# A change to a kernel

A Trainium2 kernel in raw Bass. Each change is traced through the code before it is run; then its result is given, and at the end why.

## The inputs

From the reference program:

~~~python
kernel_name = 'mk_macaron_d1_jaxref_r8_0dd04a'
~~~

The reference program's inputs, by name, type and shape:

~~~text
L0_attn_x: float32 [1, 2048, 128]
L0_attn_in_w: float32 [128, 512]
L0_attn_conv_w: float32 [256, 1, 4]
L0_attn_conv_b: float32 [256]
L0_attn_x_proj_w: float32 [256, 96]
L0_attn_dt_w: float32 [64, 256]
L0_attn_dt_b: float32 [256]
L0_attn_A_log: float32 [256, 16]
L0_attn_D: float32 [256]
L0_attn_out_w: float32 [256, 128]
L0_attn_norm_w: float32 [128]
L0_ffn_Wqkv: float32 [6, 128, 3072]
L0_ffn_q_scale: float32 [6, 64]
L0_ffn_k_scale: float32 [6, 64]
L0_ffn_Wo: float32 [6, 1024, 128]
L0_ffn_ln_g: float32 [6, 128]
L0_ffn_ln_b: float32 [6, 128]
L0_ffn_W1: float32 [6, 128, 682]
L0_ffn_b1: float32 [6, 682]
L0_ffn_W2: float32 [6, 341, 128]
L0_ffn_b2: float32 [6, 128]
~~~

## The kernel

This version passes the check below. Parts that the changes do not touch are left out, as marked.

~~~python
import numpy as np
import concourse.bass as bass
from concourse import mybir
from contextlib import ExitStack
F32 = mybir.dt.float32
F32R = mybir.dt.float32r
BF16 = mybir.dt.bfloat16
ALU = mybir.AluOpType
ACT = mybir.ActivationFunctionType
AX = mybir.AxisListType
L = 2048
D = 128
NT = 16
NL = 6
N = NT * NL
RAMP = 28
H = 16
UNITS = N // 4 + 1
# ... lines 19 to 22 left out
M_NW, M_CB, M_D, M_CW, M_AL = 0, 1, 3, 5, 13
NM = 45
def build(nc, xT, consts, wqk, wvo, w1, w2, lpar, qks, mpar, in_w, xp_w, dt_w, out_w, out):
    ctx = ExitStack()
    with ctx:
        def sb(name, shape, dt=F32):
            return ctx.enter_context(nc.sbuf_tensor(name, shape, dt))
        def sem(name):
            return ctx.enter_context(nc.semaphore("s_" + name))
        X = sb("X", [128, L])
        C = sb("C", [128, 512 + 1024 + 128])
        ident, onesd, centre, conv_m = (C[:, 128 * i:128 * i + 128] for i in range(4))
        tab0 = C[:, 512:1536]
        MK = sb("MK", [128, 128], BF16)
        LP = sb("LP", [128, NL * NP])
        QKS = sb("QKS", [128, 256])
        MP = sb("MP", [128, NM])
        TAB = sb("TAB", [128, 4, 4, 64])
        SS = sb("SS", [128, 2, 32])
        SL = sb("SL", [128, 2, 32])
        RN = sb("RN", [128, 2, 32])
        MX = sb("MX", [128, 2, 16])
        SM = sb("SM", [128, 2, 16])
        RI = sb("RI", [128, 2, 16])
# ... lines 47 to 52 stand in the diff
        MD = nc.dram_tensor("MD", (NL, 128, 2048), F32, kind="Internal").ap()
        EB = sb("EB", [128, 3])
        eps, lnb, eps2 = EB[:, 0:1], EB[:, 1:2], EB[:, 2:3]
        PS = ctx.enter_context(nc.psum_tensor("PS", [128, 4, 1024], F32))
        PSB = PS[:, :, :].rearrange("p s (h n) -> p (s h) n", h=2)
        top = [0]
        def take(n):
            top[0] += n
            assert top[0] <= 33762, top[0]
            return ARENA[:, top[0] - n:top[0]]
        def heads(ap, n=H):
            return ap.rearrange("p (h d) -> p h d", h=n)
        def bc(ap, n):
            return ap.unsqueeze(2).broadcast_to([128, ap.shape[1], n])
        def by_pairs(ap):
            return ap.rearrange("p (h t) -> p h t", h=8)
        def by_halves(ap):
            return ap.rearrange("p (s j k) -> p s j k", s=2, j=H)
        def tables(act):
            return act.add_instruction(mybir.InstLoadActFuncSet(
                name=nc.get_next_instruction_name(), act_func_set_id=EXP_LN, ins=[], outs=[]))
        A, B = take(L + 1), take(L + 1)
# ... lines 75 to 92 left out
        SXI, RSI = (SQ[:, 0:512], SQ[:, 512:1024], SQ[:, 0:512], SX), (T2[:, 0:512], T2[:, 512:1024], T2[:, 0:512], RS)
        top[0] = 0
        DB = [take(1024).rearrange("p (b t) -> p b t", b=2) for _ in range(2)]
        PR = [take(1024).rearrange("p (b t) -> p b t", b=2) for _ in range(2)]
# ... lines 97 to 99 left out
        MRS, MRH, HB = (take(L) for _ in range(3))
        XPW = take(192)
        assert top[0] <= 2 * (L + 1) + 6336
        top[0] = 2 * (L + 1) + 6336
        UC, RES, DL, DU = (take(2 * L).rearrange("p (c b t) -> p c b t", c=4, b=2) for _ in range(4))
        Y = DU
# ... lines 106 to 109 left out
        DTW, OTW, DG = MW[0:65, 0:256], MW[:, 256:512], MW[:, 512:768]
        top[0] = 28354
        INW, SQX = take(512), take(1536)
        top[0] = 15554
        XCM = take(L)
        HR, SEL = WH[:, 0:L], WL[:, 0:32]
        NA = MP[:, M_AL:M_AL + 32]
        PSF = PS[:, :, :].rearrange("p s n -> p (s n)")
        SXT, RST, XCT = SQ[:, 0:512], SQ[:, 512:1024], T2[:, 0:512]
        def unit_tiles(u):
            return range(4 * u, 4 * u + 4) if u < UNITS - 2 else range(2 * u + N - 2 * UNITS, 2 * u + N - 2 * UNITS + 2)
        def unit(u):
            if u < UNITS - 2:
                return 512 * (u % 4), 512, slice(0, 512)
            o = 256 * (u - UNITS + 2)
            return 1536 + o, 256, slice(o, o + 256)
        const0_in, tab_in, const_in, out_put = (sem(n) for n in ("const0_in", "tab_in", "const_in", "out_put"))
        x_in = [sem(f"x_in{c}") for c in range(4)]
        ws_in = [sem(f"ws_in{g}") for g in range(2)]
        vo_in, mv_done, mv_ev, mv_put, mv_in, qk_in = (sem(n) for n in (
            "vo_in", "mv_done", "mv_ev", "mv_put", "mv_in", "qk_in"))
# ... lines 131 to 138 stand in the diff
        w_hi, w_lo = ([sem(f"{n}{g}") for g in ("q", "k", "va", "vb")] for n in ("w_hi", "w_lo"))
        q_done, k_done, va_done, vb_done = sem("q_done"), sem("k_done"), sem("va_done"), sem("vb_done")
        q_sq, k_sq, q_rot, k_rot, q_add, k_add, q_ss, k_ss = (sem(a + b) for b in (
            "_sq", "_rot", "_add", "_ss") for a in "qk")
        ss_max, ss_ln, rn_done, q_nrm, k_nrm, va_ev, vb_ev = (sem(n) for n in (
            "ss_max", "ss_ln", "rn_done", "q_nrm", "k_nrm", "va_ev", "vb_ev"))
        qT_done, kT_done, PT_done = (sem(n + "_done") for n in ("qT", "kT", "PT"))
        qT_ev, kT_ev, PT_ev, o_ev = (sem(n + "_ev") for n in ("qT", "kT", "PT", "o"))
        car_done, car_ev = sem("car_done"), sem("car_ev")
        S_done, mx_done, sub_done, exp_done, sm_done, ri_done = (sem(n + "_done") for n in (
            "S", "mx", "sub", "exp", "sm", "ri"))
        p_nrm, pv_done, oT_done, res_done = (sem(n) for n in ("p_nrm", "pv_done", "oT_done", "res_done"))
# ... lines 151 to 159 stand in the diff
            "u", "g", "c0", "cv", "uc", "re", "xp", "xd", "xh", "xl"))
        m_dt, m_min, m_ex, m_sp, m_dl, m_du, m_dw = (sem("m_" + n) for n in (
            "dt", "min", "ex", "sp", "dl", "du", "dw"))
        m_bc, m_bev, m_cs, m_pr, m_dg, m_y, m_yd, m_out, m_done = (sem("m_" + n) for n in (
            "bc", "bev", "cs", "pr", "dg", "y", "yd", "out", "done"))
        m_da, m_db, m_sc = ([sem(f"m_{n}{b}") for b in range(2)] for n in ("da", "db", "sc"))
        def mean_in(pe, r, c):
            if r == 0:
                pe.wait_ge(x_in[c], 16)
            else:
                pe.wait_ge(m_done, c + 1)
                if c < 2:
                    pe.wait_ge(m_bev, 63 + c)
                elif c == 2:
                    pe.wait_ge(m_sc[0], 64)
                    pe.wait_ge(m_sc[1], 64)
            nc.tensor.matmul(PS[:, c, 0:512], centre, X[:, 512 * c:512 * c + 512], start=True, stop=True).then_inc(i_mu, 1)
        def var_in(pe, r, c):
            pe.wait_ge(i_sq, 4 * r + c + 1)
            nc.tensor.matmul(PS[:, c, 512:1024], onesd, SXI[c], start=True, stop=True).then_inc(i_var, 1)
        def tensor_stack(pe, r):
            n0, c0, l0 = N * r, UNITS * r, NL * r
            def after_tile(eng, sem, n):
                if n >= 0:
                    eng.wait_ge(sem, n0 + min(n, N - 1) + 1)
            def after_chunk(eng, sem, c):
                if c >= 0:
                    eng.wait_ge(sem, c0 + min(c, N // 4 - 1) + 1)
            def project(n, g, slot, done):
                x = slice(128 * (n % 12), 128 * (n % 12) + 128)
                for j in range(2):
# ... lines 191 to 194 left out
                    last = nc.tensor.matmul(o, XH[:, x], WH[:, s], start=False, stop=True)
                last.then_inc(done, 1)
            def keep_clock(k, bank):
                for _ in range(k):
                    nc.tensor.matmul(PSB[:, bank, 0:256], centre, X[:, 0:256], start=True, stop=True)
# ... lines 200 to 255 left out
            def merge_products(half):
                wv, wo = (VO0[:, 0:1024], VO0[:, 1024:2048]) if half < 2 else (WS[:, 0:1024], WS[:, 1024:2048])
                for g in range(4):
                    w = slice(512 * (half % 2) + 128 * g, 512 * (half % 2) + 128 * g + 128)
                    for u in range(2):
                        a, b = 64 * u, 64 * u + 64
                        last = nc.tensor.matmul(PS[:, 3, 512 * u + 128 * g:512 * u + 128 * g + 128], wv[a:b, w], wo[a:b, w],
                                                start=True, stop=True, skip_group_check=True)
                last.then_inc(mv_done, 1)
# ... lines 265 to 278 left out
            def transposes(slot, src, done):
                for j in range(8):
                    last = nc.tensor.transpose(PS[:, slot, 128 * j:128 * j + 128], src[:, 128 * j:128 * j + 128], ident)
                last.then_inc(done, 1)
# ... lines 283 to 292 left out
            def k_transpose(n):
# ... lines 294 to 303 left out
                if n % 4 == 2:
                    after_chunk(pe, res_done, (n - 3) // 4)
# ... lines 306 to 310 left out
            def carry(n):
# ... lines 312 to 314 left out
                if n == 0:
                    pe.wait_ge(pad_set, r + 1)
# ... lines 317 to 322 left out
            def score_tiles(n, pairs, slot=3):
                q, kt = heads(QT[n % 2], 8), by_pairs(KT[n % 2])
                for hp in pairs:
                    for win in range(4):
                        for par in range(2):
                            a, b, c = 64 * par, 64 * par + 64, 512 * par + 64 * hp
                            last = nc.tensor.matmul(
                                PS[32 * win:32 * win + 32, slot, c:c + 64], q[a:b, hp, 32 * win:32 * win + 32],
                                kt[a:b, hp, 32 * win:32 * win + 64], start=False, stop=True, skip_group_check=True)
                return last
# ... lines 333 to 341 left out
            def scores(n):
# ... lines 343 to 347 left out
                if n == 0:
                    pe.wait_ge(i_done, 4 * r + 4)
                    if r == 0:
                        pe.wait_ge(masks_set, 1)
# ... lines 352 to 368 left out
            def value_products(n, bank):
                for i in range(8):
                    for win in range(4):
                        k = win + i // 4 - 1
                        v = V3[(n - 1) % 3] if k < 0 else V3[n % 3] if k == 3 else V4[n % 2][:, 512 * k:512 * k + 512]
                        last = nc.tensor.matmul(
                            PSB[32 * win:32 * win + 32, bank, 0:128], PTS[:, 128 * i + 32 * win:128 * i + 32 * win + 32],
                            v[:, 128 * (i % 4):128 * (i % 4) + 128], start=i == 0, stop=i == 7, skip_group_check=True)
                last.then_inc(pv_done, 1)
            def values(n):
                if not 0 <= n < N:
                    return
                pe.wait_ge(PT_ev, n0 + n + 1)
                pe.wait_ge(v_in[n % 2], 256 * ((n0 + n) // 2 + 1))
                if n % 4 == 2:
                    pe.wait_ge(car_ev, n0 + n + 3)
                if n % 4 == 1:
                    after_chunk(pe, f_ln, (n - 5) // 4)
                value_products(n, 2)
            def out_products(u, bank):
                for i, n in enumerate(unit_tiles(u)):
                    last = nc.tensor.transpose(PSB[:, bank, 128 * i:128 * i + 128], OT4[:, 128 * (n % 4):128 * (n % 4) + 128], ident)
                last.then_inc(oT_done, 1)
            def out_transpose(x):
                if not 0 <= x < N or x % 4 != 3:
                    return
                pe.wait_ge(o_ev, n0 + x + 1)
                if r == 0 and (x + 3) % NT == 2:
# ... lines 397 to 403 stand in the diff
                    return
                c = x // 4
                pe.wait_ge(res_done, c0 + c + 1)
                pe.wait_ge(kT_ev, n0 + x + 4)
                centre_product(c, 3)
            def bias_products(n):
                if r == 1 or not 0 <= n < N or n % NT != 1:
                    return
                l = n // NT
                pe.wait_ge(w1_in, 16 * (l + 1))
                if l == 0:
                    pe.wait_ge(const_in, 32)
                pe.wait_ge(kT_ev, n + 1)
                for half in range(2):
                    for j, (f0, fn) in enumerate(CH):
                        f = slice(341 * half + f0, 341 * half + f0 + fn)
                        last = nc.tensor.matmul(PSB[0:fn, 3, 3 * half + j:3 * half + j + 1], W1[:, f],
                                                LP[:, l * NP + P_B:l * NP + P_B + 1], start=True, stop=True, skip_group_check=True)
                last.then_inc(b_mul, 1)
            def variance_product(u, bank):
                q0, w, x = unit(u)
                sq = SX if u < UNITS - 2 else SXT[:, x]
                nc.tensor.matmul(PSB[:, bank, 0:w], onesd, sq, start=True, stop=True).then_inc(f_var, 1)
            def ffn_variance(x):
# ... lines 428 to 430 left out
                pe.wait_ge(f_sq, c0 + c + 1)
                pe.wait_ge(kT_ev, n0 + x + 4)
                variance_product(c, 2)
            def up_products(u, j, bank):
                (f0, fn), (q0, w, x) = CH[j], unit(u)
                for half in range(2):
                    o = PSF[0:fn, 512 * bank + w * half:512 * bank + w * half + w]
                    f = slice(341 * half + f0, 341 * half + f0 + fn)
                    nc.tensor.matmul(o, W1L[:, f], XNH[:, x], start=True, stop=False, skip_group_check=True)
                    nc.tensor.matmul(o, W1H[:, f], XNL[:, x], start=False, stop=False, skip_group_check=True)
                    last = nc.tensor.matmul(o, W1H[:, f], XNH[:, x], start=False, stop=True, skip_group_check=True)
                last.then_inc(f_hg[j], 1)
            def ffn_up0(x):
# ... lines 444 to 446 left out
                pe.wait_ge(f_lo, c0 + c + 1)
# ... lines 448 to 450 left out
            def ffn_up1(x):
# ... lines 452 to 454 left out
                pe.wait_ge(f_lo, c0 + c + 1)
# ... lines 456 to 458 left out
            def ffn_up2(x):
# ... lines 460 to 462 left out
                pe.wait_ge(f_lo, c0 + c + 1)
# ... lines 464 to 466 left out
            def down_products(u, bank):
                q0, w, x = unit(u)
                if u >= UNITS - 2:
                    pe.wait_ge(x_half, 5 * r + u - 4 * (NL - 1) + 1)
                    nc.tensor.matmul(PSB[:, bank, 0:w], ident, X[:, q0:q0 + w], start=True, stop=False)
                for j, (f0, fn) in enumerate(CH):
                    h = HG[0:fn, 512 * j + x.start:512 * j + x.stop]
                    if u >= UNITS - 2:
                        pe.wait_ge(f_h[j], c0 + u + 1)
                    last = nc.tensor.matmul(PSB[:, bank, 0:w], W2[u // 4 % 2 if u < UNITS - 1 else 1][0:fn, 128 * j:128 * j + 128],
                                            h, start=j == 0 and u < UNITS - 2, stop=j == 2)
                last.then_inc(f_y, 1)
            def ffn_down(x):
# ... lines 480 to 482 left out
                for j in range(3):
                    pe.wait_ge(f_h[j], c0 + c + 1)
# ... lines 485 to 489 left out
            def finish_tiles():
                def tile(sem, n):
                    pe.wait_ge(sem, n0 + n + 1)
                def units(sem, u):
                    pe.wait_ge(sem, c0 + u + 1)
                u = UNITS - 3
# ... lines 496 to 534 left out
                units(res_done, u + 1)
# ... lines 536 to 549 left out
                units(res_done, u + 2)
# ... lines 551 to 628 left out
        def accumulate(pe, k):
# ... lines 630 to 635 left out
            for b in range(2):
                last = nc.tensor.matmul(PSB[:, 6 + b, :], ident, PR[k % 2][:, b, :], start=n == 0, stop=n == 15,
                                        skip_group_check=True)
            last.then_inc(m_y, 1)
# ... lines 640 to 642 left out
        def norm_mean(pe, c, bank):
            nc.tensor.matmul(PSB[:, bank, :], centre, X[:, 512 * c:512 * c + 512], start=True, stop=True).then_inc(m_mu, 1)
# ... lines 645 to 648 left out
        def tensor_mamba(pe):
# ... lines 650 to 671 left out
            def x_project(c):
                pe.wait_ge(m_uc, c + 1)
                pe.wait_ge(m_re, c + 1)
                for b in range(2):
                    last = nc.tensor.matmul(PSB[0:96, 4 + c, :], XPW[:, 96 * b:96 * b + 96], UC[:, c, b, :],
                                            start=b == 0, stop=b == 1)
                last.then_inc(m_xp, 1)
            def delta(c):
# ... lines 680 to 683 left out
                for b in range(2):
                    last = nc.tensor.matmul(PSB[:, 2 * c + b, :], DTW[:, 128 * b:128 * b + 128], HB[0:65, chunks[c]],
                                            start=True, stop=True)
                last.then_inc(m_dt, 1)
            gate_in(0)
            x_project(0)
            gate_in(1)
            gate_in(2)
            x_project(1)
            gate_in(3)
            x_project(2)
            pe.wait_ge(m_one, 1)
            delta(0)
            x_project(3)
            for c in range(1, 4):
                delta(c)
            def spread(k):
                h, n, pair = k // 16, k % 16, 2 * (k % 2)
                if k >= 2:
                    pe.wait_ge(m_bev, k - 1)
                    if k == 2:
# ... lines 705 to 711 stand in the diff
                last.then_inc(m_bc, 1)
            def spare_products(n):
                for _ in range(n):
                    nc.tensor.matmul(PSB[:, 6, 0:256], centre, X[:, 0:256], start=True, stop=True)
            spread(0)
            spread(1)
            for k in range(63):
                h = k // 16 - 1
                finish = 0 <= h and k % 16 == 5
                if finish:
                    pe.wait_ge(m_bev, k + 1)
                    mamba_out(pe, h, 2)
                    accumulate(pe, k - 1)
                    pe.wait_ge(m_done, h + 1)
                if k == 0:
                    pe.wait_ge(m_dl, 4)
                    pe.wait_ge(m_xs, 1)
                    spare_products(10)
# ... lines 730 to 740 left out
        def mamba_out(pe, c, bank):
            pe.wait_ge(m_yd, 2 * c + 2)
            for b in range(2):
                last = nc.tensor.matmul(PSB[:, bank, :], OTW[:, 128 * b:128 * b + 128], Y[:, c, b, :],
                                        start=b == 0, stop=b == 1)
            last.then_inc(m_out, 1)
        def scalar_stack(act, r):
            n0, c0, l0 = N * r, UNITS * r, NL * r
# ... lines 749 to 753 left out
            def rsqrt_in(c):
# ... lines 755 to 759 left out
                act.activation(RSI[c], RSI[c], ACT.Exp, scale=-0.5).then_inc(i_rs, 1)
            def high_input(k):
                x, q0 = slice(512 * (k % 3), 512 * (k % 3) + 512), 512 * (k % 4)
                if k < 4:
                    act.wait_ge(i_done, 4 * r + k + 1)
                else:
                    act.wait_ge(f_done, c0 + k - 3)
# ... lines 767 to 771 left out
                act.activation(XH[:, x], A[:, q0:q0 + 512], ACT.Copy).then_inc(x_hi, 1)
# ... lines 773 to 775 left out
            def high_weights(l, g):
                s = slice(1024 * g, 1024 * g + 1024)
                if g < 2:
# ... lines 779 to 781 left out
                    act.activation(WH[:, s], WS[:, s], ACT.Copy).then_inc(w_hi[g], 1)
# ... lines 783 to 790 left out
                act.activation(WH[:, s], MS[:, 1024 * (g - 2):1024 * (g - 2) + 1024], ACT.Copy).then_inc(w_hi[g], 1)
            def keep_merged(n):
# ... lines 793 to 798 left out
                act.activation(MS[:, 1024 * t:1024 * t + 1024], PS[:, 3, :], ACT.Copy).then_inc(mv_ev, 1)
# ... lines 800 to 813 left out
            def split_up(l):
                act.wait_ge(w1_in, 16 * (l0 + l + 1))
                if l:
                    for j in range(3):
                        act.wait_ge(f_hg[j], c0 + 4 * l)
                if r == 0 and l == 0:
                    act.wait_ge(const_in, 32)
                act.activation(W1H[:, :], W1, ACT.Copy, scale=LP[:, l * NP + P_G:l * NP + P_G + 1]).then_inc(w1_hi, 1)
# ... lines 822 to 843 left out
            def inverse_norms(n):
# ... lines 845 to 852 left out
                act.activation(RN[:, n % 2, :], SL[:, n % 2, :], ACT.Exp, scale=-0.5, bias=lnb).then_inc(rn_done, 1)
            def v_evacuate_low(n, slot=2):
# ... lines 855 to 859 left out
                act.activation(VT[n % 2][:, 0:1024], PS[:, slot, :], ACT.Copy).then_inc(va_ev, 1)
                if n == 0:
                    v_evacuate_high(0, 1)
            def v_evacuate_high(n, slot=3):
# ... lines 864 to 868 left out
                act.activation(VT[n % 2][:, 1024:2048], PS[:, slot, :], ACT.Copy).then_inc(vb_ev, 1)
            def q_evacuate(n, slot=2):
# ... lines 871 to 875 left out
                act.activation(QT[n % 2], PS[:, slot, :], ACT.Copy).then_inc(qT_ev, 1)
            def k_evacuate(n, slot=1):
# ... lines 878 to 884 left out
                act.activation(by_pairs(KT[n % 2])[:, :, 32:160], by_pairs(PS[:, slot, :]), ACT.Copy).then_inc(kT_ev, 1)
            def carry_evacuate(n):
# ... lines 887 to 891 left out
                if n % 4 == 0:
                    act.wait_ge(car_done, (n0 + n) // 4 + 1)
                    act.activation(dst, by_pairs(PSB[:, 2 if n else 5, 0:256]), ACT.Copy).then_inc(car_ev, 1)
                else:
                    act.wait_ge(kT_ev, n0 + n)
                    act.activation(dst, prev, ACT.Copy).then_inc(car_ev, 1)
            def exponentials(n):
                if not 0 <= n < N:
                    return
                act.wait_ge(sub_done, n0 + n + 1)
                if n >= 1:
                    act.wait_ge(PT_done, n0 + n)
                else:
                    act.wait_ge(q_add, n0 + 2)
                act.activation(by_halves(P), SB.rearrange("p (j s k) -> p s j k", j=H, s=2), ACT.Exp,
                               scale=8.0).then_inc(exp_done, 1)
            def p_evacuate(n, slot=2):
                if not 0 <= n < N:
                    return
                act.wait_ge(PT_done, n0 + n + 1)
                if n >= 1:
                    act.wait_ge(pv_done, n0 + n)
                act.activation(PTS, PS[:, slot, :], ACT.Copy).then_inc(PT_ev, 1)
            def o_evacuate(n, bank=2):
                if not 0 <= n < N:
                    return
                act.wait_ge(pv_done, n0 + n + 1)
# ... lines 919 to 924 stand in the diff
                if u >= UNITS - 2:
                    act.wait_ge(k_ss, n0 + N)
                elif u:
                    act.wait_ge(f_y, c0 + u)
                sq = SX if u < UNITS - 2 else SXT[:, x]
                act.activation(sq, PSB[:, bank, 0:w], ACT.Square).then_inc(f_sq, 1)
            def ffn_square(x):
                if 0 <= x < N and x % 4 == 3:
                    square(x // 4, 3)
            def inverse_root(u, bank):
                q0, w, x = unit(u)
                rs = RS if u < UNITS - 2 else RST[:, x]
                act.wait_ge(f_var, c0 + u + 1)
                act.activation(rs, PSB[:, bank, 0:w], ACT.Ln, bias=eps).then_inc(f_ln, 1)
                act.wait_ge(f_ln, c0 + u + 1)
                act.activation(rs, rs, ACT.Exp, scale=-0.5).then_inc(f_rs, 1)
            def ffn_rsqrt(x):
                if 0 <= x < N and x % 4 == 3:
                    inverse_root(x // 4, 2)
            def high_part(u):
                q0, w, x = unit(u)
                xc = XC if u < UNITS - 2 else XCT[:, x]
                act.wait_ge(f_xm, c0 + u + 1)
                if u:
                    for j in range(3):
                        act.wait_ge(f_hg[j], c0 + min(u, UNITS - 2))
                act.activation(XNH[:, x], xc, ACT.Copy).then_inc(f_hi, 1)
# ... lines 952 to 954 left out
            def gelu(u, j, bank):
                fn, (q0, w, x) = CH[j][1], unit(u)
                l = min(u // 4, NL - 1)
                par = LP[:, l * NP:(l + 1) * NP]
                act.wait_ge(f_hg[j], c0 + u + 1)
                act.wait_ge(f_xm, c0 + u + 1)
                if r == 0 and u % 4 == 0 and u // 4 < NL:
                    act.wait_ge(b_add, u // 4 + 1)
                if u:
                    act.wait_ge(f_y, c0 + min(u, UNITS - 2))
# ... lines 965 to 982 left out
            if r == 0:
                act.wait_ge(eps_set, 1)
                tables(act)
            square_in(0)
            if r == 0:
                square_in(1)
            high_weights(0, 0)
            rsqrt_in(0)
            square_in(2 if r == 0 else 1)
            high_weights(0, 1)
            high_input(0)
            rsqrt_in(1)
            if r == 1:
                square_in(2)
            rsqrt_in(2)
            for s in range(114):
                if s == 17 + 1:
                    square_in(3)
                if s == 17 + 2:
# ... lines 1002 to 1007 stand in the diff
                if s == 19 + 4:
                    high_input(3)
                ffn_high(s - 23)
# ... lines 1011 to 1016 stand in the diff
                gelu0(s - 23)
                gelu1(s - 23)
                gelu2(s - 23)
                q_square(s - 17)
                keep_merged(s - 19)
                ffn_square(s - 22)
                v_evacuate_low(s - 19)
                restore_tables(s - 23)
                inverse_norms(s - 18)
                carry_evacuate(s - 18)
                split_input(s - 24)
                ffn_rsqrt(s - 22)
                split_v_high(s - 19)
                p_evacuate(s - 20)
                k_square(s - 17)
                split_v_low(s - 19)
                split_q(s - 17)
            u = UNITS - 3
# ... lines 1035 to 1049 left out
            square(u + 1, 4)
            o_evacuate(95)
            inverse_root(u + 1, 5)
            high_part(u + 1)
            square(u + 2, 4)
            inverse_root(u + 2, 5)
            if r == 0:
                norm_logs(act, 0, 2)
            high_part(u + 2)
            if r == 0:
                norm_logs(act, 1, 7)
            gelu(u + 1, 0, 0)
            gelu(u + 1, 1, 1)
            gelu(u + 1, 2, 3)
            gelu(u + 2, 0, 6)
            gelu(u + 2, 1, 7)
            gelu(u + 2, 2, 2)
            if r == 0:
                tables(act)
# ... lines 1069 to 1078 stand in the diff
            act.activation(MRH[:, s], PSB[:, bank, :], ACT.Ln, bias=eps2, scale=1.0 + 1e-5).then_inc(m_lnh, 1)
            act.activation(MRS[:, s], PSB[:, bank, :], ACT.Ln, bias=eps).then_inc(m_lnr, 1)
        def scalar_mamba(act):
            chunks = [slice(512 * c, 512 * c + 512) for c in range(4)]
            def first_taps(c):
                for b in (1, 0):
                    act.wait_ge(m_u, 2 * c + 2 - b)
                    act.activation(UC[:, c, b, :], PSB[:, 4 * b + c, :], ACT.Identity,
                                   scale=MP[:, M_CW + 4 * b + 3:M_CW + 4 * b + 4],
                                   bias=MP[:, M_CB + b:M_CB + b + 1]).then_inc(m_c0, 1)
            act.wait_ge(m_mu, 4)
            act.activation(SQX[:, 0:512], PSB[:, 3, :], ACT.Square).then_inc(m_sq, 1)
            first_taps(0)
            norm_logs(act, 3, 7)
            act.wait_ge(m_lnh, 4)
            act.activation(MRH[:, chunks[3]], MRH[:, chunks[3]], ACT.Exp, scale=-0.5).then_inc(m_rh, 1)
            first_taps(1)
            act.wait_ge(m_lnr, 3)
            act.activation(MRS[:, 0:1536], MRS[:, 0:1536], ACT.Exp, scale=-0.5).then_inc(m_rs, 1)
            first_taps(2)
            act.wait_ge(m_lnr, 4)
            act.activation(MRS[:, chunks[3]], MRS[:, chunks[3]], ACT.Exp, scale=-0.5).then_inc(m_rs, 1)
            first_taps(3)
            def keep_high(c):
                act.wait_ge(m_xp, c + 1)
                act.activation(HR[64:96, chunks[c]], PSB[64:96, 4 + c, :], ACT.Copy).then_inc(m_xh, 1)
            for c in range(4):
# ... lines 1106 to 1109 left out
                for b in range(2):
                    act.wait_ge(m_g, 2 * c + b + 1)
                    last = act.activation(RES[:, c, b, :], PSB[:, 4 * b + c, :], ACT.Silu)
                last.then_inc(m_re, 1)
# ... lines 1114 to 1116 left out
            for c in range(4):
                act.wait_ge(m_min, c + 1)
                act.activation(DL[:, c, :, :], DL[:, c, :, :], ACT.Exp).then_inc(m_ex, 1)
# ... lines 1120 to 1123 left out
            def evacuate(k):
# ... lines 1125 to 1130 left out
                act.activation(BC[k % 3], PSF[:, 1024 * (k % 2):1024 * (k % 2) + 1024], ACT.Copy).then_inc(m_bev, 1)
            def keep_state(k):
                if k < 48:
# ... lines 1134 to 1137 left out
                    act.activation(CS[:, 2 * n:2 * n + 2], ST[k % 3][:, :, 511], ACT.Copy).then_inc(m_cs, 1)
            def decay(k, b):
# ... lines 1140 to 1142 left out
                act.activation(PSB[:, 4 + b, :], DL[:, h, b, :], ACT.Exp,
                               scale=NA[:, 16 * b + n:16 * b + n + 1]).then_inc(m_da[b], 1)
            act.wait_ge(m_neg, 1)
# ... lines 1146 to 1154 left out
        def layer_tables(l, g):
            scale = QKR[:, (l - 1) * 256:l * 256] if l else QKS[:, :]
            nc.vector.tensor_tensor(
                TAB[:, g, :, :], tab0[:, 256 * g:256 * g + 256].rearrange("p (a b) -> p a b", a=4),
                scale.rearrange("p (a b) -> p a b", a=4), ALU.mult).then_inc(tab_set, 1)
        def vector_stack(dve, r):
            n0, c0, l0 = N * r, UNITS * r, NL * r
            def scale_in(c):
                q0, rs = 512 * c, RSI[c]
                dve.wait_ge(i_rs, 4 * r + c + 1)
                nc.vector.tensor_tensor(A[0:64, q0:q0 + 512], PS[0:64, c, 0:512], rs[0:64, :], ALU.mult)
                nc.vector.tensor_tensor(A[64:128, q0 + 1:q0 + 513], PS[64:128, c, 0:512], rs[64:128, :],
                                        ALU.mult).then_inc(i_done, 1)
            def w1_low(l):
                dve.wait_ge(w1_hi, l0 + l + 1)
                nc.vector.scalar_tensor_tensor(W1L[:, :], W1, LP[:, l * NP + P_G:l * NP + P_G + 1], W1H[:, :].bitcast(F32),
                                               ALU.mult, ALU.subtract).then_inc(w1_lo, 1)
# ... lines 1172 to 1184 left out
            def q_rotate1(n):
# ... lines 1186 to 1188 left out
                dve.wait_ge(tab_set, 4 * (l0 + n // NT) + n % 4 + 1)
# ... lines 1190 to 1245 left out
            def subtract_max(n, slot=3):
# ... lines 1247 to 1251 left out
                nc.vector.tensor_tensor(heads(SB), heads(PS[:, slot, :]), bc(MX[:, n % 2, :], 64),
                                        ALU.subtract).then_inc(sub_done, 1)
# ... lines 1254 to 1262 left out
            def unit_residual(u, bank):
                q0, w, x = unit(u)
                dve.wait_ge(oT_done, c0 + u + 1)
                nc.vector.tensor_tensor(B[0:64, q0:q0 + w], PSB[0:64, bank, 0:w], A[0:64, q0:q0 + w], ALU.add)
                nc.vector.tensor_tensor(B[64:128, q0 + 1:q0 + w + 1], PSB[64:128, bank, 0:w], A[64:128, q0 + 1:q0 + w + 1],
                                        ALU.add).then_inc(res_done, 1)
# ... lines 1269 to 1271 left out
            def normalise(u, bank):
                q0, w, x = unit(u)
                xc, rs = (XC, RS) if u < UNITS - 2 else (XCT[:, x], RST[:, x])
                dve.wait_ge(f_rs, c0 + u + 1)
                if u >= UNITS - 2:
                    dve.wait_ge(k_add, n0 + N)
                elif u:
                    dve.wait_ge(f_lo, c0 + u)
                nc.vector.tensor_tensor(xc, PSB[:, bank, 0:w], rs, ALU.mult).then_inc(f_xm, 1)
            def half_input(u):
                q0, w, x = unit(u)
                k = u - 4 * (NL - 1)
                dve.wait_ge(res_done, c0 + u + 1)
                nc.vector.scalar_tensor_tensor(X[0:64, q0:q0 + w], B[0:64, q0:q0 + w], 0.5, X[0:64, q0:q0 + w],
                                               ALU.mult, ALU.add)
                nc.vector.scalar_tensor_tensor(X[64:128, q0:q0 + w], B[64:128, q0 + 1:q0 + w + 1], 0.5,
                                               X[64:128, q0:q0 + w], ALU.mult, ALU.add).then_inc(x_half, 1)
# ... lines 1289 to 1293 left out
            def gate(u, j, bank):
                fn, (q0, w, x) = CH[j][1], unit(u)
                l = min(u // 4, NL - 1)
                par, h = LP[:, l * NP:(l + 1) * NP], HG[0:fn, 512 * j + x.start:512 * j + x.stop]
                dve.wait_ge(f_gelu[j], c0 + u + 1)
# ... lines 1299 to 1309 left out
            def low_part(u):
                q0, w, x = unit(u)
                dve.wait_ge(f_hi, c0 + u + 1)
                nc.vector.tensor_tensor(XNL[:, x], XCT[:, x], XNH[:, x].bitcast(F32), ALU.subtract).then_inc(f_lo, 1)
            def half_output(u, bank):
                q0, w, x = unit(u)
                b2 = LP[:, (NL - 1) * NP + P_B2:(NL - 1) * NP + P_B2 + 1]
                dve.wait_ge(f_y, c0 + u + 1)
                dve.wait_ge(b2_half, 1)
                dve.wait_ge(x_half, 5 * r + u - 4 * (NL - 1) + 1)
                if u >= UNITS - 2:
                    nc.vector.tensor_scalar(X[:, q0:q0 + w], PSB[:, bank, 0:w], b2, None, ALU.add, ALU.bypass).then_inc(f_done, 1)
                    return
                nc.vector.scalar_tensor_tensor(X[0:64, q0:q0 + w], PSB[0:64, bank, 0:w], b2[0:64, :],
                                               X[0:64, q0:q0 + w], ALU.add, ALU.add)
                nc.vector.scalar_tensor_tensor(X[64:128, q0:q0 + w], PSB[64:128, bank, 0:w], b2[64:128, :],
                                               X[64:128, q0:q0 + w], ALU.add, ALU.add).then_inc(f_done, 1)
            def ffn_residual(x):
# ... lines 1328 to 1330 left out
                l, q0 = c // 4, 512 * (c % 4)
# ... lines 1332 to 1335 left out
                dve.wait_ge(f_y, c0 + c + 1)
                nc.vector.scalar_tensor_tensor(A[0:64, q0:q0 + 512], PSB[0:64, 3, :], par[0:64, P_B2:P_B2 + 1],
                                               B[0:64, q0:q0 + 512], ALU.add, ALU.add)
                nc.vector.scalar_tensor_tensor(A[64:128, q0 + 1:q0 + 513], PSB[64:128, 3, :],
                                               par[64:128, P_B2:P_B2 + 1], B[64:128, q0 + 1:q0 + 513],
                                               ALU.add, ALU.add).then_inc(f_done, 1)
                if c % 4 == 3:
                    w1_low(l + 1)
                    if l + 1 == NL - 1:
                        dve.wait_ge(w2_in[1], 16 * (3 * r + 3))
                        nc.vector.tensor_scalar(W2[1], W2[1], 0.5, None, ALU.mult, ALU.bypass).then_inc(w2_half, 1)
            nc.vector.memset(A[64:128, 0:1], 0.0)
            if r == 0:
                dve.wait_ge(const0_in, 16)
                dve.wait_ge(tab_in, 32)
                nc.vector.tensor_copy(MK[:, :], C[:, 1536:1664]).then_inc(masks_set, 1)
                for g in range(4):
                    layer_tables(0, g)
            scale_in(0)
# ... lines 1355 to 1361 stand in the diff
                    dve.wait_ge(mv_done, t + 1)
                    nc.vector.tensor_copy(MS[:, 1024 * t:1024 * t + 1024], PS[:, 3, :]).then_inc(mv_ev, 1)
            for s in range(114):
                if s == 18 + 2:
                    scale_in(3)
                    if r == 0:
                        dve.wait_ge(const_in, 32)
                        b2 = LP[:, (NL - 1) * NP + P_B2:(NL - 1) * NP + P_B2 + 1]
                        nc.vector.tensor_scalar(b2, b2, 0.5, None, ALU.mult, ALU.bypass).then_inc(b2_half, 1)
                if s == 18 + 4:
                    w1_low(0)
                residual(s - 23)
                k_rotate2(s - 19)
                k_sums(s - 19)
                row_sums(s - 21)
                floor_sums(s - 19)
                gate0(s - 24)
                gate1(s - 24)
                gate2(s - 24)
# ... lines 1381 to 1389 left out
            u = UNITS - 3
# ... lines 1391 to 1433 left out
        def vector_mamba(dve):
# ... lines 1435 to 1459 left out
                taps(c)
            def keep_ranks(c):
                dve.wait_ge(m_xp, c + 1)
                nc.vector.tensor_copy(HB[0:64, chunks[c]], PSB[0:64, 4 + c, :]).then_inc(m_xd, 1)
            def low_ranks(c):
                dve.wait_ge(m_xh, c + 1)
                nc.vector.tensor_tensor(HR[96:128, chunks[c]], PSB[64:96, 4 + c, :], HR[64:96, chunks[c]].bitcast(F32),
                                        ALU.subtract).then_inc(m_xl, 1)
            def bounded(c):
                dve.wait_ge(m_dt, c + 1)
                nc.vector.tensor_scalar(DL[:, c, :, :], PSB[:, 2 * c:2 * c + 2, :], 20.0, None,
                                        ALU.min, ALU.bypass).then_inc(m_min, 1)
            def step(c):
                dve.wait_ge(m_sp, c + 1)
                nc.vector.tensor_tensor(DL[:, c, :, :], PSB[:, 2 * c:2 * c + 2, :], DL[:, c, :, :], ALU.max).then_inc(m_dl, 1)
            def input_step(c):
                dve.wait_ge(m_dl, 4)
                nc.vector.tensor_tensor(DU[:, c, :, :], DL[:, c, :, :], UC[:, c, :, :], ALU.mult).then_inc(m_dw, 1)
# ... lines 1478 to 1484 stand in the diff
                                               ALU.mult, ALU.bypass)
            last.then_inc(m_dg, 1)
            low_ranks(0)
            keep_ranks(1)
            low_ranks(1)
            keep_ranks(2)
            bounded(0)
            low_ranks(2)
            keep_ranks(3)
            bounded(1)
            low_ranks(3)
            bounded(2)
            step(0)
            bounded(3)
            for c in range(1, 4):
                step(c)
            input_step(2)
            input_step(3)
# ... lines 1503 to 1560 left out
        def pool_stack(pool, r):
            n0, c0, l0 = N * r, UNITS * r, NL * r
            def low_input(k):
                x, src = slice(512 * (k % 3), 512 * (k % 3) + 512), A[:, 512 * (k % 4):512 * (k % 4) + 512]
                pool.wait_ge(x_hi, N // 4 * r + k + 1)
                nc.gpsimd.tensor_tensor(XL[:, x], src, XH[:, x].bitcast(F32), ALU.subtract).then_inc(x_lo, 1)
# ... lines 1567 to 1569 left out
            def low_weights(l, g):
# ... lines 1571 to 1573 left out
                nc.gpsimd.tensor_tensor(WL[:, s], src, WH[:, s].bitcast(F32), ALU.subtract).then_inc(w_lo[g], 1)
# ... lines 1575 to 1599 left out
                a = heads(QN[n % 2])
                pool.wait_ge(rn_done, n0 + n + 1)
                pool.wait_ge(q_add, n0 + n + 1)
                nc.gpsimd.tensor_tensor(a, a, bc(RN[:, n % 2, 0:16], 64), ALU.mult).then_inc(q_nrm, 1)
            def k_normalise(n):
                if not 0 <= n < N:
                    return
                a = heads(KN[n % 2])
                pool.wait_ge(rn_done, n0 + n + 1)
                pool.wait_ge(k_add, n0 + n + 1)
                nc.gpsimd.tensor_tensor(a, a, bc(RN[:, n % 2, 16:32], 64), ALU.mult).then_inc(k_nrm, 1)
            def p_normalise(n):
                if not 0 <= n < N:
                    return
                pool.wait_ge(ri_done, n0 + n + 1)
                nc.gpsimd.tensor_tensor(
                    by_halves(P), by_halves(P), RI[:, n % 2, :].unsqueeze(1).unsqueeze(3).broadcast_to([128, 2, H, 32]),
                    ALU.mult).then_inc(p_nrm, 1)
            def low_part(u):
# ... lines 1619 to 1624 stand in the diff
            if r == 0:
                nc.gpsimd.memset(V3[2], 0.0)
                nc.gpsimd.memset(KT[1], 0.0).then_inc(pad_set, 1)
            low_weights(0, 0)
            low_input(0)
            low_weights(0, 1)
            if r == 1:
                pool.wait_ge(m_yd, 8)
                pool.wait_ge(m_out, 3)
                nc.gpsimd.memset(V3[2], 0.0)
                nc.gpsimd.memset(KT[1], 0.0).then_inc(pad_set, 1)
            for s in range(113):
                if s == 17 + 1:
                    low_weights(0, 3)
                    low_input(1)
                if s == 17 + 2:
                    low_weights(0, 2)
                if s == 17 + 5:
                    low_input(2)
                if s == 17 + 8:
                    low_input(3)
# ... lines 1646 to 1651 stand in the diff
                w_low_v_high(s - 19)
                k_normalise(s - 18)
                input_low(s - 24)
                w_low_v_low(s - 19)
                w_low_q(s - 17)
            k_add_halves(95)
            p_normalise(93)
            k_normalise(95)
            q_normalise(95)
            low_part(UNITS - 3)
            p_normalise(94)
            p_normalise(95)
            if r == 0:
                for c in range(3):
                    squares(pool, c)
        def squares(pool, c):
            s = slice(512 * c, 512 * c + 512)
            pool.wait_ge(m_xc, c + 1)
            nc.gpsimd.tensor_tensor(SQX[:, s], XCM[:, s], XCM[:, s], ALU.mult).then_inc(m_sq, 1)
        def pool_mamba(pool):
            nc.gpsimd.memset(HB[64:65, :], 1.0).then_inc(m_one, 1)
            pool.wait_ge(m_one, 1)
            for c in range(4):
                s = slice(512 * c, 512 * c + 512)
                pool.wait_ge(m_rs, 1 + (c == 3))
                pool.wait_ge(m_xc, c + 1)
                nc.gpsimd.tensor_tensor(MRS[:, s], MRS[:, s], XCM[:, s], ALU.mult).then_inc(m_xn, 1)
# ... lines 1679 to 1708 left out
        def sync_stack(sp, r):
            n0, c0, l0 = N * r, UNITS * r, NL * r
# ... lines 1711 to 1757 left out
            for n in range(N):
# ... lines 1759 to 1781 left out
                if 1 <= l < NL - 1 and T == 13:
                    sp.wait_ge(f_y, c0 + 4 * l)
# ... lines 1784 to 1786 left out
        def _(sp):
# ... lines 1788 to 1793 left out
            sp.wait_ge(f_done, UNITS)
# ... lines 1795 to 1801 left out
            for u, a, b in ((UNITS - 3, 0, 1536), (UNITS - 2, 1536, 1792), (UNITS - 1, 1792, 2048)):
                sp.wait_ge(f_done, UNITS + u + 1)
# ... lines 1804 to 1806 left out
        def _(act):
            scalar_stack(act, 0)
            act.wait_ge(f_done, UNITS)
# ... lines 1810 to 1812 left out
        def _(pe):
            tensor_stack(pe, 0)
            pe.wait_ge(f_done, UNITS)
# ... lines 1816 to 1818 left out
        def _(dve):
            vector_stack(dve, 0)
            dve.wait_ge(f_done, UNITS)
# ... lines 1822 to 1824 left out
        def _(pool):
            nc.gpsimd.memset(eps, 1e-5)
            nc.gpsimd.memset(eps2, 1e-10)
            nc.gpsimd.memset(lnb, float(8 * np.log(2.0))).then_inc(eps_set, 1)
            pool_stack(pool, 0)
            pool.wait_ge(f_done, UNITS)
# ... lines 1831 to 1908 left out
~~~

## The check

Each version is built for the chip and then run in the instruction-level simulator with its race detector on. The run must end, and the outputs must be finite and agree with the reference within bounds. A version can fail by a data race, a semaphore race, a deadlock, NaN or inf, wrong values, a read of memory that it has not written, or a refusal by the build. The simulator fills memory that was never written with NaN and refuses most reads of bytes that still belong to an earlier tile.

## Change 1, to the kernel above

~~~diff
--- before.py
+++ after.py
@@ -47,6 +47,7 @@
         WH, WL = sb("WH", [128, 4096], F32R), sb("WL", [128, 4096], F32R)
         XH, XL = sb("XH", [128, 1536], F32R), sb("XL", [128, 1536], F32R)
         W1H, W1L = sb("W1H", [128, 682], F32R), sb("W1L", [128, 682], F32R)
+        CR = sb("CR", [128, 128], F32R)
         XNH, XNL = sb("XNH", [128, 512], F32R), sb("XNL", [128, 512], F32R)
         ARENA = sb("ARENA", [128, 33762])
         VT1 = sb("VT1", [128, 2048])
@@ -131,8 +132,8 @@
         w2_in = [sem(f"w2_in{i}") for i in range(2)]
         w1_in, inw_in, mw_in = sem("w1_in"), sem("inw_in"), sem("mw_in")
         v_in = [sem(f"v_in{i}") for i in range(2)]
-        eps_set, pad_set, masks_set, edge_set, tab_set = (sem(n) for n in (
-            "eps_set", "pad_set", "masks_set", "edge_set", "tab_set"))
+        eps_set, pad_set, masks_set, tab_set = (sem(n) for n in (
+            "eps_set", "pad_set", "masks_set", "tab_set"))
         i_mu, i_sq, i_var, i_ln, i_rs, i_done = (sem("i_" + n) for n in (
             "mu", "sq", "var", "ln", "rs", "done"))
         x_hi, x_lo, w1_hi, w1_lo = (sem(n) for n in ("x_hi", "x_lo", "w1_hi", "w1_lo"))
@@ -151,9 +152,10 @@
         f_mu, f_sq, f_var, f_ln, f_rs, f_xm, f_hi, f_lo, f_y, f_done = (
             sem("f_" + n) for n in ("mu", "sq", "var", "ln", "rs", "xm", "hi", "lo", "y", "done"))
         b_mul, b_add = sem("b_mul"), sem("b_add")
+        f_bh, f_bl = sem("f_bh"), sem("f_bl")
         f_hg, f_gelu, f_h = ([sem(f"f_{n}{j}") for j in range(3)] for n in ("hg", "gelu", "h"))
         w2_half, b2_half, x_half = sem("w2_half"), sem("b2_half"), sem("x_half")
-        m_sel, m_na, m_neg, m_one = (sem("m_" + n) for n in ("sel", "na", "neg", "one"))
+        m_set, m_neg, m_one = (sem("m_" + n) for n in ("set", "neg", "one"))
         m_mu, m_xc, m_sq, m_var, m_lnh, m_lnr, m_rh, m_rs, m_hb, m_xn, m_xs = (sem("m_" + n) for n in (
             "mu", "xc", "sq", "var", "lnh", "lnr", "rh", "rs", "hb", "xn", "xs"))
         m_u, m_g, m_c0, m_cv, m_uc, m_re, m_xp, m_xd, m_xh, m_xl = (sem("m_" + n) for n in (
@@ -397,7 +399,12 @@
                     pe.wait_ge(b_add, (x + 3) // NT + 1)
                 out_products(x // 4, 3)
             def centre_product(u, bank):
-                q0, w, o = unit(u)
+                q0, w, x = unit(u)
+                if u < UNITS - 2:
+                    pe.wait_ge(f_bl, (UNITS - 2) * r + u + 1)
+                    nc.tensor.matmul(PSB[:, bank, 0:w], CR[:, :], XNL[:, x], start=True, stop=False)
+                    nc.tensor.matmul(PSB[:, bank, 0:w], CR[:, :], XNH[:, x], start=False, stop=True).then_inc(f_mu, 1)
+                    return
                 nc.tensor.matmul(PSB[:, bank, 0:w], centre, B[:, q0:q0 + w], start=True, stop=True).then_inc(f_mu, 1)
             def ffn_centre(x):
                 if not 0 <= x < N or x % 4 != 3:
@@ -705,7 +712,7 @@
                         pe.wait_ge(m_db[0], 1)
                 else:
                     pe.wait_ge(m_dl, k + 1)
-                    pe.wait_ge(m_sel, 1)
+                    pe.wait_ge(m_set, 2)
                 for j in range(2):
                     one = SEL[64:128, n + 16 * j:n + 16 * j + 1].broadcast_to([64, 128])
                     last = nc.tensor.matmul(PSB[:, pair + j, :], one, HR[64:128, chunks[h]], start=True, stop=True)
@@ -919,6 +926,16 @@
                 if n >= 4:
                     act.wait_ge(oT_done, c0 + n // 4)
                 act.activation(OT4[:, 128 * (n % 4):128 * (n % 4) + 128], PSB[:, bank, 0:128], ACT.Copy).then_inc(o_ev, 1)
+            def sum_high(x):
+                if not 0 <= x < N or x % 4 != 3 or x // 4 >= UNITS - 2:
+                    return
+                u = x // 4
+                act.wait_ge(res_done, c0 + u + 1)
+                if u:
+                    for j in range(3):
+                        act.wait_ge(f_hg[j], c0 + u)
+                q0, w, o = unit(u)
+                act.activation(XNH[:, o], B[:, q0:q0 + w], ACT.Copy).then_inc(f_bh, 1)
             def square(u, bank):
                 q0, w, x = unit(u)
                 act.wait_ge(f_mu, c0 + u + 1)
@@ -1002,6 +1019,7 @@
                     rsqrt_in(3)
                     high_input(2)
                     if r == 0:
+                        act.activation(CR[:, :], centre, ACT.Copy)
                         act.wait_ge(const_in, 32)
                 if s == 19 + 2:
                     split_up(0)
@@ -1011,6 +1029,7 @@
                 split_k(s - 18)
                 exponentials(s - 20)
                 o_evacuate(s - 21)
+                sum_high(s - 22)
                 q_evacuate(s - 19)
                 v_evacuate_high(s - 19)
                 k_evacuate(s - 19)
@@ -1069,10 +1088,10 @@
                 norm_logs(act, 2, 0)
                 act.wait_ge(m_lnh, 3)
                 act.activation(MRH[:, 0:1536], MRH[:, 0:1536], ACT.Exp, scale=-0.5).then_inc(m_rh, 1)
-                act.activation(NA, NA, ACT.Exp).then_inc(m_na, 1)
+                act.activation(NA, NA, ACT.Exp).then_inc(m_set, 1)
                 for a in (64, 96):
                     last = act.activation(SEL[a:a + 32, :], ident[a:a + 32, a:a + 32], ACT.Copy)
-                last.then_inc(m_sel, 1)
+                last.then_inc(m_set, 1)
         def norm_logs(act, c, bank):
             s = slice(512 * c, 512 * c + 512)
             act.wait_ge(m_var, c + 1)
@@ -1355,7 +1374,7 @@
             scale_in(1)
             if r == 1:
                 gate_out(dve, 3)
-            nc.vector.memset(B[64:128, 0:1], 0.0).then_inc(edge_set, 1)
+            nc.vector.memset(B[64:128, 0:1], 0.0)
             scale_in(2)
             if r == 0:
                 for t in range(2):
@@ -1478,7 +1497,7 @@
             keep_ranks(0)
             for g in range(4):
                 layer_tables(0, g)
-            dve.wait_ge(m_na, 1)
+            dve.wait_ge(m_set, 1)
             nc.vector.tensor_scalar(NA, NA, -1.0, None, ALU.mult, ALU.bypass).then_inc(m_neg, 1)
             for b in range(2):
                 last = nc.vector.tensor_scalar(DG[:, 128 * b:128 * b + 128], ident, MP[:, M_D + b:M_D + b + 1], None,
@@ -1619,6 +1638,13 @@
                 q0, w, x = unit(u)
                 pool.wait_ge(f_hi, c0 + u + 1)
                 nc.gpsimd.tensor_tensor(XNL[:, x], XC, XNH[:, x].bitcast(F32), ALU.subtract).then_inc(f_lo, 1)
+            def sum_low(x):
+                if not 0 <= x < N or x % 4 != 3 or x // 4 >= UNITS - 2:
+                    return
+                u = x // 4
+                pool.wait_ge(f_bh, (UNITS - 2) * r + u + 1)
+                q0, w, o = unit(u)
+                nc.gpsimd.tensor_tensor(XNL[:, o], B[:, q0:q0 + w], XNH[:, o].bitcast(F32), ALU.subtract).then_inc(f_bl, 1)
             def ffn_low(x):
                 if 0 <= x < N and x % 4 == 3:
                     low_part(x // 4)
@@ -1646,6 +1672,7 @@
                 ffn_low(s - 23)
                 k_add_halves(s - 18)
                 p_normalise(s - 20)
+                sum_low(s - 22)
                 w_low_k(s - 18)
                 q_normalise(s - 18)
                 q_add_halves(s - 17)
~~~

### Trace

**Step 1. Hunks in order.**
- `CR`, [128,128] F32R in SBUF: 512 bytes per partition.
- `edge_set` leaves the semaphore list.
- `f_bh`, `f_bl` are added. `m_sel` and `m_na` become one `m_set`.
- `centre_product`: for u < UNITS-2 it waits on `f_bl`, then runs two F32R matmuls (CR by XNL, CR by XNH) into `PSB[:, bank, 0:w]`.
- `spread`: waits `m_set` 2.
- Scalar `sum_high`: writes XNH from B, increments `f_bh`.
- Scalar: copies `centre` to CR in run 0. `sum_high(s - 22)` goes after `o_evacuate`.
- NA and SEL both increment `m_set`.
- The memset of `B[64:128, 0:1]` loses its increment.
- Vector: waits `m_set` 1 before negating NA.
- Pool `sum_low`: writes XNL = B - XNH, increments `f_bl`. It is called with `s - 22` in the pool loop.

**Step 2. Space and semaphore count.** Semaphores: three removed (`edge_set`, `m_sel`, `m_na`), three added (`f_bh`, `f_bl`, `m_set`), so the total is unchanged. SBUF grows by 512 bytes. The full sum needs NP, which is left out, so it cannot be formed. The visible tensors come to about 219.4 KB before LP, against the 224 KiB (229376 bytes) that the Trainium skill's SBUF page gives as active. This already exceeds 224 KiB less the 16 KiB descriptor scratch, so the passing build does not apply that reserve. No sign of refusal.

**Step 3. `m_set`.** Can the wait at 1 be met by the SEL increment? Both increments come from the scalar queue, NA first. The PSUM page calls the ScalarE queue strict FIFO, and NA's own completion gives value 1. The vector engine waits 1 for NA. The tensor engine waits 2 for `last`, the second SEL copy. All other uses in the print agree. No fault here.

**Step 4. Edge memset.** Who orders column 0 of B against the new scalar read? `sum_high` waits `res_done`, incremented by vector instructions queued long after the memset. Pool's read comes after `f_bh`, hence after the same increment. No printed line waits on `edge_set`.

**Step 5. CR, its producer and operands.** `act.activation(CR[:, :], centre, ACT.Copy)` runs at s = 19 in run 0, before `sum_high(3)` at s = 25. The first tensor read follows `f_bl`, which follows pool's wait on `f_bh`, a later increment on the scalar queue. `centre` in C has by then been read by the tensor engine for `i_mu`, upstream of the scalar square. Operands are both F32R in SBUF and the output is 512 fp32 columns, one bank. The first matmul has `start=True` and the second accumulates. Both operands of pool's subtract are in SBUF, as pool requires.

**Step 6. Reuse of XNH and XNL.** Can `sum_high(u)` overwrite XNH while the up products of u-1 read it? It waits `f_hg[j]` at c0+u for all three j, the last read of each chunk. XNL: pool waits `f_bh`, which carries those waits. Later `high_part(u)` rewrites XNH after `f_xm`, which follows `f_rs`, `f_var`, `f_sq`, `f_mu`; `f_mu` is the second CR matmul, itself after `f_bl`. Both centre reads and pool's read of XNH are therefore over. `low_part(u)` follows `f_hi`. For u = 0 of run 1, the engines have waited `f_done` at UNITS. This chain holds.

**Step 7. Value of the split.** XNH is B rounded and XNL is the remainder rounded, so their sum keeps B closely. Both read `B[:, q0:q0+w]`, the same slice the old matmul read, with the upper half's one-column shift included. The matrix values of `centre` are not printed, so whether CR holds them exactly is open.

**Step 8. Counts of `f_bh` and `f_bl`, by hand.** N = 96, UNITS = 25, UNITS-2 = 23. Both helpers act on x % 4 == 3 with x // 4 < 23, so they should serve u = 0 to 22, x = 3 to 91.
- First trip: s = 25, x = 3, u = 0. Scalar makes `f_bh` 1, pool waits 1 and makes `f_bl` 1. `centre_product(0)` waits 1.
- Middle: s = 69, x = 47, u = 11. `f_bh` 12, `f_bl` 12, the wait is 12.
- Near the end: s = 109, x = 87, u = 21. `f_bl` 22, the wait is 22.
- Last: u = 22 needs x = 91, so s = 113.

Does each loop reach s = 113? Scalar has `for s in range(114)`, so yes. Pool has `for s in range(113)`, whose last s is 112, giving x = 90, and 90 % 4 is 2, so `sum_low` returns.

**Step 9. Is unit 22 served after pool's loop?** The tail is printed whole: `k_add_halves(95)`, `p_normalise(93)`, `k_normalise(95)`, `q_normalise(95)`, `low_part(UNITS - 3)`, `p_normalise(94)`, `p_normalise(95)`, then `squares` in run 0. `p_normalise(s - 20)` ends at 92 in the loop and resumes at 93, which confirms the trip count. No `sum_low(91)` appears, and `low_part(22)` increments `f_lo`, not `f_bl`. In run 0, `f_bl` stops at 22.

**Step 10. Who needs 23?** `centre_product(22, ...)` takes the new branch because 22 < 23, and waits `f_bl` at 23*0 + 22 + 1 = 23. The tensor loop's call of `ffn_centre`, which makes this call, is in lines left out, but scalar at s = 113 runs `ffn_square(91)`, then `square(22, 3)`, which waits `f_mu` at 23. The only printed increments of `f_mu` are in `centre_product`, one per unit. Could run 1's increments rescue it? Pool must first pass `low_part(22)`, which waits `f_hi` 23; that needs `f_xm` 23, then `f_rs`, `f_var`, `f_sq` and `f_mu` 23. Pool, scalar and tensor all stop, and pool cannot reach run 1. This is a certain hang.

**Step 11. Mid-loop order, briefly.** Scalar now waits `res_done` for u before `k_evacuate(x + 3)`, whereas the tensor centre waited `kT_ev` at x + 4 afterwards. `out_transpose(x)` needs only `o_ev` at x + 1 among the printed waits, and that comes before `sum_high`. The tensor schedule itself is left out, so an earlier cycle cannot be excluded, but it would be the same kind of failure.

**Step 12. Weighing.** The merged semaphore, the edge memset, CR and the XNH/XNL reuse all close. The missing pool call for unit 22 stands on every schedule: 22 increments against a wait for 23. The forecast is a deadlock near the end of the first stack.

Verdict before the run: it deadlocks (chance of passing: 3 in 100).

### Result

The version deadlocked.

~~~text
DeadlockException: Deadlock detected!
simulate(): machine quiescent with 10 timeline(s) still parked — deadlock:
  Core 0: PE waits for PL, PL waits for ACT, ACT waits for PE.
  Core 0: PE is stuck at I-31710 (Matmult, kernel.py:405): s_f_bl (Sem196) is 22 and must be >= 23. PL I-60177 (TensorTensor, kernel.py:1647) would add 1, but comes 309 instructions after I-59626, where PL is stuck; 21 more instructions would add to it.
  Core 0: PL is stuck at I-59626 (EventSemaphore, just before kernel.py:1629): s_rn_done (Sem159) is 95 and must be >= 96. ACT I-8333 (Activation, kernel.py:860) would add 1, but comes 6 instructions after I-8323, where ACT is stuck; 96 more instructions would add to it.
  Core 0: ACT is stuck at I-8323 (EventSemaphore, just before kernel.py:947): s_f_mu (Sem183) is 22 and must be >= 23. PE I-31711 (Matmult, kernel.py:406) would add 1, but comes 1 instruction after I-31710, where PE is stuck; 27 more instructions would add to it.
  Core 0: SP is stuck at I-1929 (DMACopy, kernel.py:1755): s_va_ev (Sem162) is 94 and must be >= 95. ACT I-8327 (Activation, kernel.py:867) would add 1, but comes 3 instructions after I-8323, where ACT is stuck; 97 more instructions would add to it.
  Core 0: DVE is stuck at I-54110 (TensorReduce, kernel.py:1264): s_S_done (Sem173) is 94 and must be >= 95. PE I-31796 (Matmult, kernel.py:331) would
~~~

## Trying a fix

Steps 8 to 10 found it: PE stops with `s_f_bl` at 22, needing 23, because `sum_low(91)` never runs. PL waits in the tail on `s_rn_done` 96, behind ACT's `s_f_mu` 23. The missing call must therefore precede `k_normalise(95)`.

~~~diff
--- before.py
+++ after.py
@@ -1684,4 +1684,5 @@
             k_add_halves(95)
             p_normalise(93)
+            sum_low(91)
             k_normalise(95)
             q_normalise(95)
~~~

The call raises `f_bl` to 23 in the first stack and 46 in the second. Its wait on `f_bh` is met by `sum_high(91)`, which ACT queues before its `f_mu` wait, and `p_normalise(93)` keeps its order from the loop. No semaphore or memory is added. What remains is a later fault hidden by the stop, such as a race around `XNL` or `B` in the finish, or a cycle in run 1; the printed waits show none. Chance of passing: 85 in 100.

The patched version passed the check.

The run confirms that `sum_low(91)` in pool's tail supplies the missing `f_bl` count and that no second fault stopped the check; the patched version was not run on a chip. The patch cures the fault, adds no wait but the call's own on `f_bh`, which the design needs, and gives up no part of the change. The run does not show whether the call could stand elsewhere before `k_normalise(95)`: a place before `p_normalise(93)` would be safe only if `res_done` for unit 22 does not depend on that call, and the tensor and vector lines that settle this are left out.

## Why change 1 failed

The deciding rule is that a wait for at least a count needs increments that add up to that count reachable before it; the code and the message give it. Before the change, `centre_product` read `B` directly with `centre` and waited on no count from pool, so the one trip by which pool's loop is shorter than scalar's could not starve it.

A chip would hang too: the count is in the program, and the Trainium skill's page on debugging hangs lists unsatisfiable semaphore waits as a cause.

The trace in hindsight. The forecast was right, and by the real cause; steps 8 and 9 decided it.

Step 2's "about 219.4 KB before LP" is the sum for the passing version, 219,416 bytes without `CR`; with `CR` it is 219,928.

Step 10 rested on a left-out call of `ffn_centre`, the one that reaches `centre_product(22, ...)`, which the PE line confirms. Step 11 is false in saying that `out_transpose(x)` needs only `o_ev` among the printed waits: in run 0, at x = 15, 31, ..., it also waits `b_add`, as the context of the `centre_product` hunk shows. Step 11 left an earlier cycle open; the patched version keeps the loop order and passed, so there is none. The same pass answers step 7's doubt as far as the check goes: with `centre` copied into `CR`, the outputs stay within bounds.

To carry over. When a helper that produces a semaphore count is added to software-pipelined loops on several engines, compute the last index from each engine's own trip count and offset, and check that each engine's tail makes the calls its loop does not reach.
